# A change to a kernel

A Trainium2 kernel in raw Bass. Each change is traced through the code before it is run; then its result is given, and at the end why.

## The inputs

The reference program's inputs, by name, type and shape:

~~~text
L0_attn_x: float32 [16, 256, 128]
L0_attn_Wq: float32 [128, 128]
L0_attn_bq: float32 [128]
L0_attn_Wk: float32 [128, 32]
L0_attn_bk: float32 [32]
L0_attn_Wv: float32 [128, 32]
L0_attn_bv: float32 [32]
L0_attn_Wo: float32 [128, 128]
L0_attn_bo: float32 [128]
L0_attn_g1: float32 [128]
L0_attn_b1: float32 [128]
L0_attn_Wf1: float32 [128, 512]
L0_attn_bf1: float32 [512]
L0_attn_Wf2: float32 [512, 128]
L0_attn_bf2: float32 [128]
L0_attn_g2: float32 [128]
L0_attn_b2: float32 [128]
L0_ffn_gate_w: float32 [8, 128]
L0_ffn_w1: float32 [8, 448, 128]
L0_ffn_w2: float32 [8, 128, 448]
L0_ffn_w3: float32 [8, 448, 128]
~~~

## The kernel

This version passes the check below. Parts that the changes do not touch are left out, as marked.

~~~python
from contextlib import ExitStack
import numpy as np
import concourse.bass as bass
from concourse import mybir
P = 128
B, T, D = 16, 256, 128
NTOK = B * T
NT = NTOK // P
TPB = T // P
NH, NKV, HD = 16, 4, 8
G = NH // NKV
WIN = 32
NBLK = T // WIN
KW = 2 * WIN
DFF = 512
FC = DFF // P
E, FE = 8, 448
# ... lines 18 to 24 stand in the diff
VW = NKV * HD + NKV
NEG = -1e30
def layer(nc, x, wqkv, bqkv, wo, bo, g1, b1, g2, b2, wf1, bf1, wf2, bf2, gate, w1, w3, w2,
          ident, cosf, sinf, maskadd, qmask, vmask, tri, rev, tilegrid, xs, ys, out):
    F32, BF16, I32 = mybir.dt.float32, mybir.dt.bfloat16, mybir.dt.int32
    ALU, ACT, AX = mybir.AluOpType, mybir.ActivationFunctionType, mybir.AxisListType
    ds = bass.ds
    ctx = ExitStack()
    with ctx:
# ... lines 34 to 39 left out
        x1_sb = sb("x1_sb", [P, NT, D])
        h2T_sb = sb("h2T_sb", [P, NTOK])
        w1_sb = sb("w1_sb", [P, E * ESTRIDE])
        w3_sb = sb("w3_sb", [P, E * ESTRIDE])
        w2_sb = sb("w2_sb", [FP, E * ESTRIDE])
        wqkv_sb = sb("wqkv_sb", [P, 192])
        bqkv_sb = sb("bqkv_sb", [P, 192])
        wo_sb = sb("wo_sb", [P, D])
        bo_sb = sb("bo_sb", [P, D])
        bf2_sb = sb("bf2_sb", [P, D])
        wf1_sb = sb("wf1_sb", [P, DFF])
        wf2_sb = sb("wf2_sb", [P, FC, D])
        cols_sb = sb("cols_sb", [P, 4 + FC])
        gate_sb = sb("gate_sb", [P, E])
        ident_sb = sb("ident_sb", [P, P])
        identb_sb = sb("identb_sb", [P, P], BF16)
        maskb_sb = sb("maskb_sb", [P, NBLK * KW], BF16)
# ... lines 57 to 99 left out
        mult = sb("mult", [P, NT, 2])
# ... lines 101 to 103 left out
        te = sb("te", [P, SLOT_TILES], I32)
        past = table(SLOT_TILES * 7)
        hbuf = sb("hbuf", [P, TPB, D])
        hT = sb("hT", [P, T])
        qkb = sb("qkb", [P, TPB, 160])
        vb = sb("vb", [P, TPB, G, 32])
        ra = sb("ra", [P, TPB, 160])
        rb = sb("rb", [P, TPB, 160])
        qr = sb("qr", [P, TPB, P])
        kr = sb("kr", [P, TPB, G, 32])
        kT = sb("kT", [P, 2, WIN + T])
        qbd = sb("qbd", [P, 2, NBLK, NKV, WIN])
        vt = sb("vt", [P, T])
        vbd = sb("vbd", [P, 2, NBLK + 1, VW])
        rmax = sb("rmax", [P, G, NBLK])
        S = sb("S", [P, G, NBLK * KW])
        pT = arena.rearrange("p (b n g q) -> p b n g q", b=2, n=2 * NBLK, g=G)
        rsum = sb("rsum", [P, NBLK, NKV])
        on = sb("on", [P, T])
        outT = sb("outT", [P, T])
# ... lines 124 to 127 left out
        h2 = sb("h2", [P, TPB, D])
        xstage = sb("xstage", [P, TPB, D])
        istage = sb("istage", [P, TPB, 2], I32)
        xsb = sb("xsb", [P, 2, D])
        xsT = sb("xsT", [P, 2, P])
        act1 = sb("act1", [P, 2, FE])
        inter = sb("inter", [P, 2, FE])
        iT = xnT[0:FP]
        ysb = sb("ysb", [P, 2, D])
        gT = arena.rearrange("p (b c n) -> p b c n", b=2, c=FC)
        gidx = sb("gidx", [P, 2, 8], I32)
# ... lines 139 to 144 stand in the diff
        xs_zeroed = sem("xs_zeroed")
        stats_a, aggr_a, rstd_a, var_a = sem("stats_a"), sem("aggr_a"), sem("rstd_a"), sem("var_a")
        xn_ready, stats_b, aggr_b, rstd_b, var_b = (sem("xn_ready"), sem("stats_b"), sem("aggr_b"),
                                                    sem("rstd_b"), sem("var_b"))
# ... lines 149 to 155 left out
        h_ready, hT_psum, hT_ready, qkv_psum, qkv_biased = (sem("h_ready"), sem("hT_psum"), sem("hT_ready"),
                                                            sem("qkv_psum"), sem("qkv_biased"))
        rope_parts, rope_ready, heads_psum, kT_ready, qbd_ready = (sem("rope_parts"), sem("rope_ready"),
                                                                   sem("heads_psum"), sem("kT_ready"), sem("qbd_ready"))
        vt_ready, vbd_ready, scores_psum, rowmax_ready, shifted = (sem("vt_ready"), sem("vbd_ready"),
                                                                   sem("scores_psum"), sem("rowmax_ready"), sem("shifted"))
        exp_ready, pT_ready, pv_psum, rsum_ready, pv_normed = (sem("exp_ready"), sem("pT_ready"), sem("pv_psum"),
                                                               sem("rsum_ready"), sem("pv_normed"))
        outT_ready, wo_psum, x1_ready, stats_2, aggr_2, var_2, rstd_2 = (
            sem("outT_ready"), sem("wo_psum"), sem("x1_ready"), sem("stats_2"), sem("aggr_2"), sem("var_2"), sem("rstd_2"))
        h2_ready, h2T_psum, h2T_ready = sem("h2_ready"), sem("h2T_psum"), sem("h2T_ready")
        staged, scattered = sem("staged"), [sem(f"scattered{i}") for i in range(TPB)]
        slots_in = [sem(f"slots_in{i}") for i in range(2)]
        xsT_psum, xsT_ready, h1_psum, h3_psum = sem("xsT_psum"), sem("xsT_ready"), sem("h1_psum"), sem("h3_psum")
        silu_ready, inter_ready, iT_psum, iT_ready = sem("silu_ready"), sem("inter_ready"), sem("iT_psum"), sem("iT_ready")
        y_psum, y_ready, y_stored = sem("y_psum"), sem("y_ready"), [sem(f"y_stored{i}") for i in range(2)]
# ... lines 172 to 175 left out
        g1c, b1c, g2c, b2c = (cols_sb[:, i:i + 1] for i in range(4))
# ... lines 177 to 189 left out
        def exists(b):
            return not isinstance(b, int) or 0 <= b < B
        def some(n):
            return not isinstance(n, int) or n > 0
        block = ctx.enter_context(nc.Block())
        @block.sync
        def _(sp):
            xv = x.rearrange("(t p) d -> p t d", p=P)
            for i in range(2):
                half = slice(i * NT // 2, (i + 1) * NT // 2)
                sp.dma_start(x_sb[:, half, :], xv[:, half, :]).then_inc(x_in[i], 16)
# ... lines 201 to 206 left out
            for dst, src in small:
                sp.dma_start(dst, src).then_inc(small_in, 16)
            sp.wait_ge(zeros_set, 1)
            xz = xs.rearrange("(p r) d -> p (r d)", p=P)
            for r0 in range(0, SLOT_TILES, 8):
                n = min(8, SLOT_TILES - r0) * D
                sp.dma_start(xz[:, r0 * D:r0 * D + n], zero_sb[:, 0:n]).then_inc(xs_zeroed, 16)
            for dst, src in ((w1_sb, w1), (w3_sb, w3), (w2_sb, w2)):
                sp.dma_start(dst, src).then_inc(weights_in, 16)
            for p in range(TPB):
                sp.wait_ge(scattered[p], 2 * 16 * B)
            def load_slots(j, p, first=False):
                if not first:
                    sp.wait_ge(xsT_psum, j - 1)
                sp.dma_start(xsb[:, p, :], xs[ds(j * P, P), :]).then_inc(slots_in[p], 16)
            def store_rows(j, p):
                sp.wait_ge(y_ready, j + 1)
# ... lines 224 to 236 stand in the diff
                for p in range(2):
                    sp.wait_ge(combined, 2 * i + p + 1)
                    sp.dma_start(ov[:, ds((2 * i + p) * 4, 4), :], osb[:, p]).then_inc(stored[p], 16)
            for p in range(2):
                sp.wait_ge(stored[p], 16 * GROUPS_A // 2)
        @block.gpsimd
        def _(pool):
# ... lines 244 to 256 left out
            def group_a2(g, p):
# ... lines 258 to 262 left out
                nc.gpsimd.tensor_copy(mu2_sb[:, ds(g * 4, 4)], mvB[:, p, :, 0]).then_inc(rstd_b, 1)
# ... lines 264 to 275 left out
            def rope(b):
                pool.wait_ge(qkv_biased, b + 1)
# ... lines 278 to 283 left out
                nc.gpsimd.tensor_tensor(r4[:, :, 1, :], q4[:, :, 0, :], s4[:, :, 1, :], ALU.mult).then_inc(rope_parts, 1)
# ... lines 285 to 298 left out
            def scatter(b):
                for t in range(TPB):
                    if some(b):
                        pool.wait_ge(scattered[t], 2 * 16 * b)
                    nc.gpsimd.tensor_copy(xstage[:, t, :], xn_sb[:, ds(b * TPB + t, 1), :].rearrange("p a d -> p (a d)"))
                    nc.gpsimd.tensor_copy(istage[:, t, :],
                                          slot[:, ds(b * TPB + t, 1), :].rearrange("p a d -> p (a d)")).then_inc(staged, 1)
                    wait_apart_pool("staged", staged, b * TPB + t + 1)
                    for c in range(2):
# ... lines 308 to 328 stand in the diff
            pool.wait_ge(x1_ready, B)
            flat = "p t d -> p (t d)"
            nc.gpsimd.tensor_tensor(x_sb.rearrange(flat), x_sb.rearrange(flat), x1_sb.rearrange(flat),
                                    ALU.add).then_inc(resid_part, 1)
            pool.wait_ge(resid_part, 1)
            nc.gpsimd.tensor_tensor(x_sb, x_sb, bc(bf2_sb.rearrange("p (a d) -> p a d", a=1), [P, NT, D]),
                                    ALU.add).then_inc(resid_ready, 1)
            for p in range(2):
                pool.wait_ge(y_stored[p], 16 * ((SLOT_TILES + 1 - p) // 2))
            def gather(i, p, first):
# ... lines 339 to 341 left out
                nc.gpsimd.tensor_copy(gidx[:, p, :], slot[:, ds(4 * i, 4), :].rearrange("p t c -> p (t c)")).then_inc(gidx_ready, 1)
# ... lines 343 to 353 left out
        def _(dve):
# ... lines 355 to 395 left out
            def keep_scores(g, p):
                dve.wait_ge(gate_psum, g + 1)
                nc.vector.tensor_copy(sc[:, ds(4 * g, 4), :].rearrange("p t e -> p (t e)"),
                                      bank[2 + p][:, 0:4 * E]).then_inc(gate_kept, 1)
# ... lines 400 to 473 left out
            nc.vector.tensor_scalar(te, tef, float(ESTRIDE), None, ALU.mult).then_inc(experts_ready, 1)
# ... lines 475 to 478 left out
            nc.vector.reciprocal(mult, mult).then_inc(mult_ready, 1)
            def h_of(b):
                if some(b):
                    dve.wait_ge(hT_psum, b)
                for t in range(TPB):
                    row = ds(b * TPB + t, 1)
                    last = nc.vector.tensor_scalar(
                        hbuf[:, t, :], xn_sb[:, row, :].rearrange("p a d -> p (a d)"),
                        mu2_sb[:, row], rs2_sb[:, row], ALU.subtract, ALU.mult)
                last.then_inc(h_ready, 1)
            def bias(b):
                dve.wait_ge(qkv_psum, b + 1)
# ... lines 491 to 497 stand in the diff
                    last = nc.vector.tensor_tensor(
                        vb[:, t], bc(src[:, t, 160:192].rearrange("p (a c) -> p a c", a=1), [P, G, 32]),
                        bc(bqkv_sb[:, 160:192].rearrange("p (a c) -> p a c", a=1), [P, G, 32]), ALU.add)
                last.then_inc(qkv_biased, 1)
            def values_T(b):
# ... lines 503 to 509 stand in the diff
                    dve.wait_ge(pv_psum, b - 1)
                nc.vector.tensor_tensor(
                    vbd[:, p, 1:NBLK + 1, 0:NKV * HD], vt.rearrange("p (n c) -> p n c", n=NBLK),
# ... lines 513 to 519 stand in the diff
                if some(b):
                    dve.wait_ge(pT_ready, G * b + g - (G - 1))
                nc.vector.tensor_tensor(S[:, g, :].rearrange("p (n k) -> p n k", k=KW), src,
                                        bc(rmax[:, g, :].rearrange("p (n a) -> p n a", a=1), [P, NBLK, KW]),
                                        ALU.subtract).then_inc(shifted, 1)
            def weights_T(b, p, g):
                dve.wait_ge(exp_ready, G * b + g + 1)
                if some(b - 1):
                    dve.wait_ge(pv_psum, b - 1)
# ... lines 529 to 535 stand in the diff
                    on.rearrange("p (n h d) -> p n h d", h=NKV, d=HD),
                    pv[:, :, 0:NKV * HD].rearrange("p n (h d) -> p n h d", d=HD),
                    bc(rsum.rearrange("p n (h a) -> p n h a", a=1), [P, NBLK, NKV, HD]), ALU.mult).then_inc(pv_normed, 1)
                dve.wait_ge(pv_normed, b + 1)
                nc.vector.transpose(outT, on).then_inc(outT_ready, 1)
# ... lines 541 to 547 stand in the diff
                    last = nc.vector.bn_stats(st2[:, t, :], x1_sb[:, ds(b * TPB + t, 1), :].rearrange("p a d -> p (a d)"))
                last.then_inc(stats_2, 1)
                if some(b):
                    dve.wait_ge(h2_ready, b)
                wait_apart_dve("stats_2", stats_2, b + 1)
                for t in range(TPB):
                    nc.vector.bn_aggr(mv2[:, t, :], st2[:, t, :]).then_inc(aggr_2, 1)
            def h2_of(b):
                dve.wait_ge(rstd_2, b + 1)
                if some(b):
                    dve.wait_ge(h2T_psum, b)
                for t in range(TPB):
                    last = nc.vector.tensor_scalar(
# ... lines 561 to 592 stand in the diff
            dve.wait_ge(consts_set, 2)
            h_of(0)
# ... lines 595 to 636 stand in the diff
                for c in range(2):
                    for t in range(4):
                        last = nc.vector.scalar_tensor_tensor(
                            osb[:, p, t, :], grow[:, p, 2 * t + c, :],
                            mult[:, ds(4 * i + t, 1), :].rearrange("p a c -> p (a c)")[:, c:c + 1],
                            osb[:, p, t, :], ALU.mult, ALU.add)
# ... lines 643 to 653 left out
        def _(act):
            act.dma_start(maskb_sb, maskadd).then_inc(mask_in, 16)
            def keep_xn(g, p):
                act.wait_ge(xn_ready, g + 1)
                nc.scalar.activation(xn_sb[:, ds(4 * g, 4), :].rearrange("p t d -> p (t d)"),
                                     xnst[:, p].rearrange("p t d -> p (t d)"), ACT.Copy).then_inc(xn_kept, 1)
            def take_xnT(g, p, first):
# ... lines 661 to 663 left out
                nc.scalar.activation(xnT[:, p, :], bank[p], ACT.Copy).then_inc(xnT_ready, 1)
# ... lines 665 to 672 left out
            nc.scalar.activation(dist, dist, ACT.Exp, scale=-1.0).then_inc(route_exp, 1)
            act.wait_ge(small_in, 16 * N_SMALL)
            def take_hT(b):
# ... lines 676 to 768 stand in the diff
            with act.Fori(1, GROUPS_A // 2) as i:
                for p in range(2):
                    gelu(2 * i + p, p, False)
        @block.tensor
        def _(pe):
            def transpose_xn(g, p, first):
# ... lines 775 to 806 left out
            nc.tensor.matmul(bank[6][:, 256:512], ones_sb, flat, start=True, stop=True).then_inc(ranks_psum, 1)
            def transpose_h(b):
                pe.wait_ge(h_ready, b + 1)
# ... lines 810 to 978 stand in the diff
                if not first:
# ... lines 980 to 986 stand in the diff
            for p in range(2):
                up(p + 1, False)
                down(p, p, True)
            with pe.Fori(1, GROUPS_A // 2 - 1) as i:
# ... lines 991 to 997 left out
def constants():
    f32 = np.float32
    p = np.arange(P)
    half = HD // 2
# ... lines 1002 to 1020 left out
def laid_out(i):
    def rows(v):
        return np.broadcast_to(v, (P, v.shape[0]))
    heads = (NKV, G, HD)
# ... lines 1025 to 1064 left out
~~~

## The check

Each version is built for the chip and then run in the instruction-level simulator with its race detector on. The run must end, and the outputs must be finite and agree with the reference within bounds. A version can fail by a data race, a semaphore race, a deadlock, NaN or inf, wrong values, a read of memory that it has not written, or a refusal by the build. The simulator fills memory that was never written with NaN and refuses most reads of bytes that still belong to an earlier tile.

## Change 1, to the kernel above

~~~diff
--- before.py
+++ after.py
@@ -18,7 +18,10 @@
 EC = 4
 FP = FE // EC
 ESTRIDE = 512
-SLOT_TILES = (2 * NTOK + E * (P - 1)) // P
+LEAD = 4
+TILES = 6
+SLOT_TILES = TILES * (B - LEAD)
+assert SLOT_TILES >= (2 * NTOK + E * (P - 1)) // P
 EPS = 1e-5
 JITTER2 = 0.02
 GROUPS_A = NT // 4
@@ -139,6 +142,8 @@
         grow = S.rearrange("p g (a d) -> p (g a) d", d=D).rearrange("p (b n) d -> p b n d", b=2)
         osb = zero_sb.rearrange("p (b t d) -> p b t d", b=2, t=4)
         bank = [ctx.enter_context(nc.psum_tensor(f"bank{i}", [P, 512], F32))[:] for i in range(8)]
+        qkv_bank, turn_bank = bank[2], bank[3]
+        h1_bank, h3_bank, iT_bank, y_bank = bank[4:8]
         small_in, x_in, weights_in = sem("small_in"), [sem(f"x_in{i}") for i in range(2)], sem("weights_in")
         mask_in = sem("mask_in")
         zeros_set, pool_consts, consts_set = sem("zeros_set"), sem("pool_consts"), sem("consts_set")
@@ -224,13 +229,12 @@
                 sp.dma_start(ys[ds(j * P, P), :], ysb[:, p, :]).then_inc(y_stored[p], 16)
             load_slots(0, 0, first=True)
             load_slots(1, 1, first=True)
-            load_slots(2, 0)
-            with sp.Fori(0, (SLOT_TILES - 3) // 2) as i:
+            with sp.Fori(0, (SLOT_TILES - 2) // 2) as i:
+                load_slots(2 * i + 2, 0)
+                store_rows(2 * i, 0)
                 load_slots(2 * i + 3, 1)
-                store_rows(2 * i, 0)
-                load_slots(2 * i + 4, 0)
                 store_rows(2 * i + 1, 1)
-            for j in range(SLOT_TILES - 3, SLOT_TILES):
+            for j in range(SLOT_TILES - 2, SLOT_TILES):
                 store_rows(j, j % 2)
             ov = out.rearrange("(t p) d -> p t d", p=P)
             with sp.Fori(0, GROUPS_A // 2) as i:
@@ -308,21 +312,21 @@
                         nc.gpsimd.indirect_dma_start(
                             xs, bass.IndirectOffsetOnAxis(ap=istage[:, t, c:c + 1], axis=0), xstage[:, t, :], None
                         ).then_inc(scattered[t], 16)
-            def step(k):
+            def step(k, scatters=0):
                 if exists(k - 2):
                     rstd2_of(k - 2)
                 if exists(k + 2):
                     rope(k + 2)
-                if exists(k):
-                    scatter(k)
+                for b in range(scatters * k, scatters * (k + 1) if scatters else 0):
+                    scatter(b)
             pool.wait_ge(xn_kept, GROUPS_A)
             rope(0)
             rope(1)
             pool.wait_ge(slots_ready, 1)
             pool.wait_ge(xs_zeroed, 16 * ((SLOT_TILES + 7) // 8))
-            for k in range(3):
-                step(k)
-            with pool.Fori(3, B - 3) as k:
+            for k in range(LEAD):
+                step(k, scatters=B // LEAD)
+            with pool.Fori(LEAD, B - 3) as k:
                 step(k)
             for k in range(B - 3, B + 2):
                 step(k)
@@ -491,7 +495,7 @@
                 if some(b):
                     dve.wait_ge(rope_ready, b)
                     dve.wait_ge(heads_psum, b)
-                src = bank[4][:, 0:TPB * 192].rearrange("p (t c) -> p t c", t=TPB)
+                src = qkv_bank[:, 0:TPB * 192].rearrange("p (t c) -> p t c", t=TPB)
                 nc.vector.tensor_tensor(qkb, src[:, :, 0:160],
                                         bc(bqkv_sb[:, 0:160].rearrange("p (a c) -> p a c", a=1), [P, TPB, 160]), ALU.add)
                 for t in range(TPB):
@@ -503,7 +507,7 @@
                 dve.wait_ge(heads_psum, b + 1)
                 if some(b):
                     dve.wait_ge(vbd_ready, b)
-                nc.vector.transpose(vt, bank[6][:, 0:T]).then_inc(vt_ready, 1)
+                nc.vector.transpose(vt, qkv_bank[:, 0:T]).then_inc(vt_ready, 1)
             def values(b, p):
                 dve.wait_ge(vt_ready, b + 1)
                 if some(b - 1):
@@ -513,7 +517,7 @@
                     bc(vmask_sb[:, 0:NKV * HD].rearrange("p (a c) -> p a c", a=1), [P, NBLK, NKV * HD]),
                     ALU.mult).then_inc(vbd_ready, 1)
             def shift(b, g):
-                src = bank[g].rearrange("p (n k) -> p n k", k=KW)
+                src = bank[g % 2].rearrange("p (n k) -> p n k", k=KW)
                 dve.wait_ge(scores_psum, G * b + g + 1)
                 nc.vector.tensor_reduce(rmax[:, g, :], src, AX.X, ALU.max).then_inc(rowmax_ready, 1)
                 dve.wait_ge(rowmax_ready, G * b + g + 1)
@@ -529,7 +533,7 @@
                 nc.vector.transpose(pT[:, p, :, g, :], S[:, g, :].rearrange("p (n q) -> p n q", q=WIN)).then_inc(pT_ready, 1)
             def norm(b):
                 dve.wait_ge(pv_psum, b + 1)
-                pv = bank[7][:, 0:NBLK * VW].rearrange("p (n c) -> p n c", c=VW)
+                pv = turn_bank[:, 0:NBLK * VW].rearrange("p (n c) -> p n c", c=VW)
                 nc.vector.reciprocal(rsum, pv[:, :, NKV * HD:VW]).then_inc(rsum_ready, 1)
                 dve.wait_ge(rsum_ready, b + 1)
                 nc.vector.tensor_tensor(
@@ -541,7 +545,7 @@
             def residual(b):
                 dve.wait_ge(wo_psum, b + 1)
                 rows = ds(b * TPB, TPB)
-                nc.vector.tensor_tensor(x1_sb[:, rows, :], bank[6][:, T:2 * T].rearrange("p (t d) -> p t d", t=TPB),
+                nc.vector.tensor_tensor(x1_sb[:, rows, :], qkv_bank[:, T:2 * T].rearrange("p (t d) -> p t d", t=TPB),
                                         x1_sb[:, rows, :], ALU.add).then_inc(x1_ready, 1)
                 wait_apart_dve("x1_ready", x1_ready, b + 1)
                 for t in range(TPB):
@@ -561,32 +565,65 @@
                         h2[:, t, :], x1_sb[:, ds(b * TPB + t, 1), :].rearrange("p a d -> p (a d)"),
                         mv2[:, t, 0:1], rstd2[:, t:t + 1], ALU.subtract, ALU.mult)
                 last.then_inc(h2_ready, 1)
-            def step(k, p):
+            def gated(j, p):
+                dve.wait_ge(h3_psum, j + 1)
+                dve.wait_ge(silu_ready, j + 1)
+                if some(j - 1):
+                    dve.wait_ge(iT_psum, j - 1)
+                nc.vector.tensor_tensor(inter[:, p, :], h3_bank[:, 0:FE], act1[:, p, :], ALU.mult).then_inc(inter_ready, 1)
+            def inter_T(j, p):
+                dve.wait_ge(iT_psum, j + 1)
+                if some(j - 1):
+                    dve.wait_ge(y_psum, j - 1)
+                nc.vector.tensor_copy(iT[:, p, :], iT_bank[0:FP, :]).then_inc(iT_ready, 1)
+            def step(k, p, j=None):
+                def tile_gated(i):
+                    if j is not None:
+                        gated(j + i, i % 2)
+                def tile_T(i):
+                    if j is not None:
+                        inter_T(j + i, i % 2)
                 if exists(k - 2):
                     norm(k - 2)
-                if exists(k):
-                    values(k, p)
-                    shift(k, 0)
-                    shift(k, 1)
-                    weights_T(k, p, 0)
-                if exists(k - 2):
-                    residual(k - 2)
-                if exists(k):
-                    shift(k, 2)
-                    weights_T(k, p, 1)
-                if exists(k + 2):
-                    bias(k + 2)
-                if exists(k + 1):
-                    values_T(k + 1)
+                tile_gated(0)
+                if exists(k - 1):
+                    weights_T(k - 1, 1 - p, 0)
+                    weights_T(k - 1, 1 - p, 1)
+                tile_T(0)
                 if exists(k + 3):
                     h_of(k + 3)
                 if exists(k):
+                    shift(k, 0)
+                tile_gated(1)
+                if exists(k + 1):
+                    values_T(k + 1)
+                if exists(k - 1):
+                    weights_T(k - 1, 1 - p, 2)
+                tile_T(1)
+                if exists(k):
+                    shift(k, 1)
+                tile_gated(2)
+                if exists(k + 2):
+                    bias(k + 2)
+                if exists(k - 1):
+                    weights_T(k - 1, 1 - p, 3)
+                tile_T(2)
+                if exists(k):
+                    shift(k, 2)
+                tile_gated(3)
+                if exists(k - 2):
+                    residual(k - 2)
+                tile_T(3)
+                if exists(k):
                     shift(k, 3)
-                    weights_T(k, p, 2)
+                tile_gated(4)
                 if exists(k - 2):
                     h2_of(k - 2)
-                if exists(k):
-                    weights_T(k, p, 3)
+                tile_T(4)
+                tile_gated(5)
+                if exists(k + 1):
+                    values(k + 1, 1 - p)
+                tile_T(5)
             dve.wait_ge(xn_kept, GROUPS_A)
             dve.wait_ge(rstd_b, GROUPS_A)
             dve.wait_ge(xb_kept, GROUPS_A)
@@ -595,42 +632,24 @@
             h_of(1)
             bias(0)
             h_of(2)
+            values_T(0)
             bias(1)
-            values_T(0)
-            for k in range(3):
+            values(0, 0)
+            for k in range(LEAD):
                 step(k, k % 2)
-            with dve.Fori(0, (B - 6) // 2) as i:
-                step(2 * i + 3, 1)
-                step(2 * i + 4, 0)
-            for k in range(B - 3, B + 2):
+            step(LEAD, LEAD % 2, 0)
+            with dve.Fori(0, (B - 4 - LEAD) // 2) as i:
+                step(2 * i + LEAD + 1, (LEAD + 1) % 2, (2 * i + 1) * TILES)
+                step(2 * i + LEAD + 2, LEAD % 2, (2 * i + 2) * TILES)
+            for k in range(B - 3, B):
+                step(k, k % 2, (k - LEAD) * TILES)
+            for k in range(B, B + 2):
                 step(k, k % 2)
-            def gated(j, p, first):
-                dve.wait_ge(h3_psum, j + 1)
-                dve.wait_ge(silu_ready, j + 1)
-                if not first:
-                    dve.wait_ge(iT_psum, j - 1)
-                nc.vector.tensor_tensor(inter[:, p, :], bank[2 + p][:, 0:FE], act1[:, p, :], ALU.mult).then_inc(inter_ready, 1)
-            def inter_T(j, p, first):
-                dve.wait_ge(iT_psum, j + 1)
-                if not first:
-                    dve.wait_ge(y_psum, j - 1)
-                nc.vector.tensor_copy(iT[:, p, :], bank[4 + p][0:FP, :]).then_inc(iT_ready, 1)
-            gated(0, 0, True)
-            gated(1, 1, True)
-            inter_T(0, 0, True)
-            gated(2, 0, False)
-            inter_T(1, 1, True)
-            with dve.Fori(0, (SLOT_TILES - 3) // 2) as i:
-                gated(2 * i + 3, 1, False)
-                inter_T(2 * i + 2, 0, False)
-                gated(2 * i + 4, 0, False)
-                inter_T(2 * i + 3, 1, False)
-            inter_T(SLOT_TILES - 1, 0, False)
             def finish(i, p, first):
                 dve.wait_ge(down_psum, i + 1)
                 if not first:
                     dve.wait_ge(stored[p], 8 * (i - p))
-                nc.vector.tensor_tensor(osb[:, p], bank[4 + p].rearrange("p (t d) -> p t d", t=4),
+                nc.vector.tensor_tensor(osb[:, p], bank[p].rearrange("p (t d) -> p t d", t=4),
                                         x_sb[:, ds(4 * i, 4), :], ALU.add).then_inc(ff_added, 1)
                 dve.wait_ge(ff_added, i + 1)
                 dve.wait_ge(gathered[p], 64 * (i - p) + 128)
@@ -676,93 +695,85 @@
                 act.wait_ge(hT_psum, b + 1)
                 if some(b):
                     act.wait_ge(qkv_psum, b)
-                nc.scalar.activation(hT, bank[7][:, T:2 * T], ACT.Identity, bias=b1c, scale=g1c).then_inc(hT_ready, 1)
+                nc.scalar.activation(hT, turn_bank[:, T:2 * T], ACT.Identity, bias=b1c, scale=g1c).then_inc(hT_ready, 1)
             def take_h2T(b):
                 act.wait_ge(h2T_psum, b + 1)
-                nc.scalar.activation(h2T_sb[:, ds(b * T, T)], bank[7][:, 0:T], ACT.Identity, bias=b2c, scale=g2c
+                nc.scalar.activation(h2T_sb[:, ds(b * T, T)], turn_bank[:, 0:T], ACT.Identity, bias=b2c, scale=g2c
                                      ).then_inc(h2T_ready, 1)
             def take_keys(b, p):
                 act.wait_ge(heads_psum, b + 1)
                 if some(b - 1):
                     act.wait_ge(scores_psum, G * (b - 1))
-                nc.scalar.activation(kT[:, p, WIN:WIN + T], bank[5][:, T:2 * T], ACT.Copy).then_inc(kT_ready, 1)
+                nc.scalar.activation(kT[:, p, WIN:WIN + T], turn_bank[:, T:2 * T], ACT.Copy).then_inc(kT_ready, 1)
             def take_queries(b, p):
                 for h in range(NKV):
-                    last = nc.scalar.activation(qbd[:, p, :, h, :], bank[5][:, 0:T].rearrange("p (n q) -> p n q", q=WIN),
+                    last = nc.scalar.activation(qbd[:, p, :, h, :], turn_bank[:, 0:T].rearrange("p (n q) -> p n q", q=WIN),
                                                 ACT.Copy, scale=qmask_sb[:, h:h + 1])
                 last.then_inc(qbd_ready, 1)
             def exps(b, g):
                 act.wait_ge(shifted, G * b + g + 1)
                 nc.scalar.activation(S[:, g, :], S[:, g, :], ACT.Exp).then_inc(exp_ready, 1)
-            def step(k, p):
-                if exists(k):
-                    for g in range(3):
-                        exps(k, g)
+            def take_xsT(j, p):
+                act.wait_ge(xsT_psum, j + 1)
+                if some(j - 1):
+                    act.wait_ge(h3_psum, j - 1)
+                nc.scalar.activation(xsT[:, p, :], y_bank[:, D:D + P], ACT.Copy).then_inc(xsT_ready, 1)
+            def silu(j, p):
+                act.wait_ge(h1_psum, j + 1)
+                if some(j - 1):
+                    act.wait_ge(inter_ready, j - 1)
+                nc.scalar.activation(act1[:, p, :], h1_bank[:, 0:FE], ACT.Silu).then_inc(silu_ready, 1)
+            def take_y(j, p):
+                act.wait_ge(y_psum, j + 1)
+                if some(j - 1):
+                    act.wait_ge(y_stored[p], 8 * (j - p))
+                nc.scalar.activation(ysb[:, p, :], y_bank[:, 0:D], ACT.Copy).then_inc(y_ready, 1)
+            def step(k, p, j=None):
+                def tile(i):
+                    if j is not None:
+                        silu(j + i, i % 2)
+                        if some(j + i):
+                            take_y(j + i - 1, 1 - i % 2)
+                        if not (isinstance(j, int) and j + i + 1 == SLOT_TILES):
+                            take_xsT(j + i + 1, 1 - i % 2)
+                tile(0)
                 if exists(k + 1):
                     take_keys(k + 1, 1 - p)
+                    take_queries(k + 1, 1 - p)
+                for i in range(1, 4):
+                    tile(i)
                 if exists(k + 3):
                     take_hT(k + 3)
                 if exists(k - 3):
                     take_h2T(k - 3)
-                if exists(k + 1):
-                    take_queries(k + 1, 1 - p)
+                tile(4)
+                tile(5)
                 if exists(k):
-                    exps(k, 3)
+                    for g in range(G):
+                        exps(k, g)
             take_hT(0)
             take_hT(1)
-            take_hT(2)
             take_keys(0, 0)
             take_queries(0, 0)
-            for k in range(3):
+            take_hT(2)
+            for k in range(LEAD):
                 step(k, k % 2)
-            with act.Fori(0, (B - 6) // 2) as i:
-                step(2 * i + 3, 1)
-                step(2 * i + 4, 0)
-            for k in range(B - 3, B + 3):
+            take_xsT(0, 0)
+            step(LEAD, LEAD % 2, 0)
+            with act.Fori(0, (B - 4 - LEAD) // 2) as i:
+                step(2 * i + LEAD + 1, (LEAD + 1) % 2, (2 * i + 1) * TILES)
+                step(2 * i + LEAD + 2, LEAD % 2, (2 * i + 2) * TILES)
+            for k in range(B - 3, B):
+                step(k, k % 2, (k - LEAD) * TILES)
+            take_y(SLOT_TILES - 1, 1)
+            for k in range(B, B + 3):
                 step(k, k % 2)
-            def take_xsT(j, p, first):
-                act.wait_ge(xsT_psum, j + 1)
-                if not first:
-                    act.wait_ge(h3_psum, j - 1)
-                nc.scalar.activation(xsT[:, p, :], bank[7][:, 0:P], ACT.Copy).then_inc(xsT_ready, 1)
-            def silu(j, p, first):
-                act.wait_ge(h1_psum, j + 1)
-                if not first:
-                    act.wait_ge(inter_ready, j - 1)
-                nc.scalar.activation(act1[:, p, :], bank[p][:, 0:FE], ACT.Silu).then_inc(silu_ready, 1)
-            def take_y(j, p, first):
-                act.wait_ge(y_psum, j + 1)
-                if not first:
-                    act.wait_ge(y_stored[p], 8 * (j - p))
-                nc.scalar.activation(ysb[:, p, :], bank[6][:, 0:D], ACT.Copy).then_inc(y_ready, 1)
-            def mstep(j, p, early=False):
-                silu(j + 1, 1 - p, early)
-                take_y(j - 1, 1 - p, early)
-                take_xsT(j + 2, p, False)
-            take_xsT(0, 0, True)
-            take_xsT(1, 1, True)
-            silu(0, 0, True)
-            silu(1, 1, True)
-            take_xsT(2, 0, False)
-            silu(2, 0, False)
-            take_y(0, 0, True)
-            take_xsT(3, 1, False)
-            silu(3, 1, False)
-            take_y(1, 1, True)
-            take_xsT(4, 0, False)
-            with act.Fori(1, (SLOT_TILES - 3) // 2) as i:
-                mstep(2 * i + 1, 1)
-                mstep(2 * i + 2, 0)
-            n = SLOT_TILES - 1
-            silu(n, n % 2, False)
-            for j in (n - 2, n - 1, n):
-                take_y(j, j % 2, False)
             def gelu(i, p, first):
                 for c in range(FC):
                     act.wait_ge(up_psum, FC * i + c + 1)
                     if not first:
                         act.wait_ge(down_psum, i - 1)
-                    nc.scalar.activation(gT[:, p, c, :], bank[c], ACT.Gelu, bias=cols_sb[:, 4 + c:5 + c]
+                    nc.scalar.activation(gT[:, p, c, :], bank[4 + c], ACT.Gelu, bias=cols_sb[:, 4 + c:5 + c]
                                          ).then_inc(gelu_ready, 1)
             for p in range(2):
                 gelu(p, p, True)
@@ -810,169 +821,193 @@
                 if some(b):
                     pe.wait_ge(hT_ready, b)
                 for t in range(TPB):
-                    last = nc.tensor.transpose(bank[7][:, T + t * P:T + (t + 1) * P], hbuf[:, t, :], ident_sb)
+                    last = nc.tensor.transpose(turn_bank[:, T + t * P:T + (t + 1) * P], hbuf[:, t, :], ident_sb)
                 last.then_inc(hT_psum, 1)
             def qkv(b):
                 pe.wait_ge(hT_ready, b + 1)
                 if some(b):
                     pe.wait_ge(qkv_biased, b)
-                for t in range(TPB):
-                    last = nc.tensor.matmul(bank[4][:, t * 192:(t + 1) * 192], hT[:, t * P:(t + 1) * P], wqkv_sb,
+                    pe.wait_ge(vt_ready, b)
+                if some(b - 4):
+                    pe.wait_ge(x1_ready, b - 4)
+                for t in range(TPB):
+                    last = nc.tensor.matmul(qkv_bank[:, t * 192:(t + 1) * 192], hT[:, t * P:(t + 1) * P], wqkv_sb,
                                             start=True, stop=True)
                 last.then_inc(qkv_psum, 1)
-            def heads(b):
+            def heads(b, hT_out):
                 pe.wait_ge(qkv_biased, b + 1)
                 pe.wait_ge(rope_ready, b + 1)
-                if some(b):
-                    pe.wait_ge(kT_ready, b)
-                    pe.wait_ge(qbd_ready, b)
-                    pe.wait_ge(vt_ready, b)
+                pe.wait_ge(hT_ready, hT_out)
                 if some(b - 2):
-                    pe.wait_ge(x1_ready, b - 2)
+                    pe.wait_ge(pv_normed, b - 2)
+                if some(b - 3):
+                    pe.wait_ge(x1_ready, b - 3)
                 for t in range(TPB):
                     cols = slice(t * P, (t + 1) * P)
-                    nc.tensor.transpose(bank[5][:, cols], qr[:, t, :], ident_sb)
-                    nc.tensor.transpose(bank[5][:, T + t * P:T + (t + 1) * P], kr[:, t].rearrange("p g c -> p (g c)"), ident_sb)
-                    last = nc.tensor.transpose(bank[6][:, cols], vb[:, t].rearrange("p g c -> p (g c)"), ident_sb)
+                    nc.tensor.transpose(turn_bank[:, cols], qr[:, t, :], ident_sb)
+                    nc.tensor.transpose(turn_bank[:, T + t * P:T + (t + 1) * P], kr[:, t].rearrange("p g c -> p (g c)"), ident_sb)
+                    last = nc.tensor.transpose(qkv_bank[:, cols], vb[:, t].rearrange("p g c -> p (g c)"), ident_sb)
                 last.then_inc(heads_psum, 1)
-            def scores(b, p, groups):
-                pe.wait_ge(qbd_ready, b + 1)
-                pe.wait_ge(kT_ready, b + 1)
-                for g in groups:
-                    if some(b):
-                        pe.wait_ge(shifted, G * b + g - (G - 1))
-                    nc.tensor.matmul(bank[g], identb_sb, maskb_sb, start=True, stop=False)
-                    rows = slice(g * 32, (g + 1) * 32)
-                    for n in range(NBLK):
-                        last = nc.tensor.matmul(bank[g][:, n * KW:(n + 1) * KW], qbd[rows, p, n].rearrange("p h q -> p (h q)"),
-                                                kT[rows, p, n * WIN:n * WIN + KW], start=False, stop=(n == NBLK - 1))
-                    last.then_inc(scores_psum, 1)
+            def scores(b, p, g):
+                if g == 0:
+                    pe.wait_ge(qbd_ready, b + 1)
+                    pe.wait_ge(kT_ready, b + 1)
+                if some(G * b + g - 1):
+                    pe.wait_ge(shifted, G * b + g - 1)
+                nc.tensor.matmul(bank[g % 2], identb_sb, maskb_sb, start=True, stop=False)
+                rows = slice(g * 32, (g + 1) * 32)
+                for n in range(NBLK):
+                    last = nc.tensor.matmul(bank[g % 2][:, n * KW:(n + 1) * KW], qbd[rows, p, n].rearrange("p h q -> p (h q)"),
+                                            kT[rows, p, n * WIN:n * WIN + KW], start=False, stop=(n == NBLK - 1))
+                last.then_inc(scores_psum, 1)
             def transpose_h2(b):
                 pe.wait_ge(h2_ready, b + 1)
                 if some(b):
                     pe.wait_ge(h2T_ready, b)
                 for t in range(TPB):
-                    last = nc.tensor.transpose(bank[7][:, t * P:(t + 1) * P], h2[:, t, :], ident_sb)
+                    last = nc.tensor.transpose(turn_bank[:, t * P:(t + 1) * P], h2[:, t, :], ident_sb)
                 last.then_inc(h2T_psum, 1)
-            def attend(b, p, hT_out, h2T_out):
-                pe.wait_ge(pT_ready, G * b + G)
-                pe.wait_ge(vbd_ready, b + 1)
-                pe.wait_ge(hT_ready, hT_out)
-                if some(h2T_out):
-                    pe.wait_ge(h2T_ready, h2T_out)
-                for n in range(NBLK):
-                    for half in range(2):
-                        last = nc.tensor.matmul(bank[7][:, n * VW:(n + 1) * VW],
-                                                pT[:, p, 2 * n + half].rearrange("p g q -> p (g q)"),
-                                                vbd[:, p, n + half, :], start=(half == 0), stop=(half == 1))
-                last.then_inc(pv_psum, 1)
-            def project(b, vt_out):
+            def attend(b, p, half, hT_out, h2T_out):
+                if half == 0:
+                    pe.wait_ge(pT_ready, G * b + G)
+                    pe.wait_ge(vbd_ready, b + 1)
+                    pe.wait_ge(hT_ready, hT_out)
+                    if some(h2T_out):
+                        pe.wait_ge(h2T_ready, h2T_out)
+                for n in range(half * NBLK // 2, (half + 1) * NBLK // 2):
+                    for i in range(2):
+                        last = nc.tensor.matmul(turn_bank[:, n * VW:(n + 1) * VW],
+                                                pT[:, p, 2 * n + i].rearrange("p g q -> p (g q)"),
+                                                vbd[:, p, n + i, :], start=(i == 0), stop=(i == 1))
+                if half == 1:
+                    last.then_inc(pv_psum, 1)
+            def project(b, qkv_out, vt_out):
                 pe.wait_ge(outT_ready, b + 1)
+                pe.wait_ge(qkv_biased, qkv_out)
                 pe.wait_ge(vt_ready, vt_out)
                 if some(b):
                     pe.wait_ge(x1_ready, b)
                 for t in range(TPB):
-                    last = nc.tensor.matmul(bank[6][:, T + t * P:T + (t + 1) * P], outT[:, t * P:(t + 1) * P], wo_sb,
+                    last = nc.tensor.matmul(qkv_bank[:, T + t * P:T + (t + 1) * P], outT[:, t * P:(t + 1) * P], wo_sb,
                                             start=True, stop=True)
                 last.then_inc(wo_psum, 1)
-            def step(k, p):
+            def expert_of(j):
+                return pe.value_load(te[0:1, ds(j, 1)], min_val=0, max_val=(E - 1) * ESTRIDE)
+            def transpose_xs(j, p):
+                pe.wait_ge(slots_in[p], 8 * (j - p) + 16)
+                if some(j):
+                    pe.wait_ge(xsT_ready, j)
+                if some(j - 1):
+                    pe.wait_ge(y_ready, j - 1)
+                nc.tensor.transpose(y_bank[:, D:D + P], xsb[:, p, :], ident_sb).then_inc(xsT_psum, 1)
+            def up_products(j, p):
+                at = expert_of(j)
+                pe.wait_ge(xsT_ready, j + 1)
+                if some(j):
+                    pe.wait_ge(silu_ready, j)
+                    pe.wait_ge(inter_ready, j)
+                nc.tensor.matmul(h1_bank[:, 0:FE], xsT[:, p, :], w1_sb[:, ds(at, FE)], start=True, stop=True).then_inc(h1_psum, 1)
+                nc.tensor.matmul(h3_bank[:, 0:FE], xsT[:, p, :], w3_sb[:, ds(at, FE)], start=True, stop=True).then_inc(h3_psum, 1)
+            def transpose_inter(j, p):
+                pe.wait_ge(inter_ready, j + 1)
+                if some(j):
+                    pe.wait_ge(iT_ready, j)
+                for c in range(EC):
+                    last = nc.tensor.transpose(iT_bank[0:FP, c * P:(c + 1) * P], inter[:, p, c * FP:(c + 1) * FP], ident_sb)
+                last.then_inc(iT_psum, 1)
+            def down_product(j, p, xsT_out):
+                at = expert_of(j)
+                pe.wait_ge(iT_ready, j + 1)
+                pe.wait_ge(xsT_ready, xsT_out)
+                if some(j):
+                    pe.wait_ge(y_ready, j)
+                for c in range(EC):
+                    last = nc.tensor.matmul(y_bank[:, 0:D], iT[:, p, c * P:(c + 1) * P], w2_sb[:, ds(at + c * P, P)],
+                                            start=(c == 0), stop=(c == EC - 1))
+                last.then_inc(y_psum, 1)
+            def step(k, p, j=None):
+                def tile_up(i):
+                    if j is not None:
+                        up_products(j + i, i % 2)
+                        if some(j + i):
+                            down_product(j + i - 1, 1 - i % 2, j + i + 1)
+                def tile_T(i):
+                    if j is not None:
+                        transpose_inter(j + i, i % 2)
+                        if not (isinstance(j, int) and j + i + 1 == SLOT_TILES):
+                            transpose_xs(j + i + 1, 1 - i % 2)
+                hT_out = k + 4 if exists(k + 3) else B
+                tile_up(0)
                 if exists(k):
-                    scores(k, p, (0, 1))
-                if exists(k - 2):
-                    project(k - 2, k + 1 if exists(k) else B)
+                    scores(k, p, 0)
+                tile_T(0)
+                if exists(k + 1):
+                    heads(k + 1, k + 3 if exists(k + 2) else B)
+                tile_up(1)
                 if exists(k):
-                    scores(k, p, (2,))
+                    scores(k, p, 1)
+                tile_T(1)
                 if exists(k + 2):
                     qkv(k + 2)
+                tile_up(2)
+                if exists(k):
+                    scores(k, p, 2)
+                tile_T(2)
+                if exists(k - 2):
+                    project(k - 2, k + 3 if exists(k + 2) else B, k + 2 if exists(k + 1) else B)
+                tile_up(3)
+                if exists(k):
+                    scores(k, p, 3)
+                tile_T(3)
                 if exists(k + 1):
-                    heads(k + 1)
-                if exists(k - 2):
+                    pe.wait_ge(kT_ready, k + 2)
+                    pe.wait_ge(qbd_ready, k + 2)
+                elif exists(k - 2):
                     pe.wait_ge(pv_normed, k - 1)
                 if exists(k - 3):
                     transpose_h2(k - 3)
                 if exists(k + 3):
                     transpose_h(k + 3)
-                if exists(k):
-                    scores(k, p, (3,))
+                tile_up(4)
                 if exists(k - 1):
-                    attend(k - 1, 1 - p, k + 4 if exists(k + 3) else B, k - 2)
+                    attend(k - 1, 1 - p, 0, hT_out, k - 2)
+                tile_T(4)
+                tile_up(5)
+                if exists(k - 1):
+                    attend(k - 1, 1 - p, 1, hT_out, k - 2)
+                tile_T(5)
             pe.wait_ge(mask_in, 16)
             transpose_h(0)
             qkv(0)
             transpose_h(1)
+            heads(0, 2)
             qkv(1)
+            pe.wait_ge(kT_ready, 1)
+            pe.wait_ge(qbd_ready, 1)
             transpose_h(2)
-            heads(0)
-            for k in range(3):
+            for k in range(LEAD):
                 step(k, k % 2)
-            with pe.Fori(0, (B - 6) // 2) as i:
-                step(2 * i + 3, 1)
-                step(2 * i + 4, 0)
-            for k in range(B - 3, B + 3):
-                step(k, k % 2)
-            pe.wait_ge(shifted, G * B)
-            pe.wait_ge(x1_ready, B)
-            pe.wait_ge(h2T_ready, B)
             pe.wait_ge(experts_ready, 1)
             pe.wait_ge(weights_in, 48)
-            def expert_of(j):
-                return pe.value_load(te[0:1, ds(j, 1)], min_val=0, max_val=(E - 1) * ESTRIDE)
-            def transpose_xs(j, p, first):
-                pe.wait_ge(slots_in[p], 8 * (j - p) + 16)
-                pe.wait_ge(xsT_ready, j)
-                nc.tensor.transpose(bank[7][:, 0:P], xsb[:, p, :], ident_sb).then_inc(xsT_psum, 1)
-            def up_products(j, p, first):
-                at = expert_of(j)
-                pe.wait_ge(xsT_ready, j + 1)
-                if not first:
-                    pe.wait_ge(silu_ready, j - 1)
-                    pe.wait_ge(inter_ready, j - 1)
-                nc.tensor.matmul(bank[p][:, 0:FE], xsT[:, p, :], w1_sb[:, ds(at, FE)], start=True, stop=True).then_inc(h1_psum, 1)
-                nc.tensor.matmul(bank[2 + p][:, 0:FE], xsT[:, p, :], w3_sb[:, ds(at, FE)], start=True, stop=True).then_inc(h3_psum, 1)
-            def transpose_inter(j, p, first):
-                pe.wait_ge(inter_ready, j + 1)
-                if not first:
-                    pe.wait_ge(iT_ready, j - 1)
-                for c in range(EC):
-                    last = nc.tensor.transpose(bank[4 + p][0:FP, c * P:(c + 1) * P], inter[:, p, c * FP:(c + 1) * FP], ident_sb)
-                last.then_inc(iT_psum, 1)
-            def down_product(j, p):
-                at = expert_of(j)
-                pe.wait_ge(iT_ready, j + 1)
-                pe.wait_ge(y_ready, j)
-                for c in range(EC):
-                    last = nc.tensor.matmul(bank[6][:, 0:D], iT[:, p, c * P:(c + 1) * P], w2_sb[:, ds(at + c * P, P)],
-                                            start=(c == 0), stop=(c == EC - 1))
-                last.then_inc(y_psum, 1)
-            def mstep(j, p, early=False):
-                up_products(j + 1, 1 - p, False)
-                down_product(j - 1, 1 - p)
-                transpose_inter(j, p, early)
-                transpose_xs(j + 2, p, False)
-            transpose_xs(0, 0, True)
-            transpose_xs(1, 1, True)
-            up_products(0, 0, True)
-            up_products(1, 1, True)
-            transpose_inter(0, 0, True)
-            transpose_xs(2, 0, False)
-            mstep(1, 1, early=True)
-            mstep(2, 0)
-            with pe.Fori(1, (SLOT_TILES - 3) // 2) as i:
-                mstep(2 * i + 1, 1)
-                mstep(2 * i + 2, 0)
-            n = SLOT_TILES - 1
-            up_products(n, n % 2, False)
-            down_product(n - 2, n % 2)
-            transpose_inter(n - 1, 1 - n % 2, False)
-            down_product(n - 1, 1 - n % 2)
-            transpose_inter(n, n % 2, False)
-            down_product(n, n % 2)
+            transpose_xs(0, 0)
+            step(LEAD, LEAD % 2, 0)
+            with pe.Fori(0, (B - 4 - LEAD) // 2) as i:
+                step(2 * i + LEAD + 1, (LEAD + 1) % 2, (2 * i + 1) * TILES)
+                step(2 * i + LEAD + 2, LEAD % 2, (2 * i + 2) * TILES)
+            for k in range(B - 3, B):
+                step(k, k % 2, (k - LEAD) * TILES)
+            down_product(SLOT_TILES - 1, 1, SLOT_TILES)
+            for k in range(B, B + 3):
+                step(k, k % 2)
             pe.wait_ge(y_ready, SLOT_TILES)
+            pe.wait_ge(h2T_ready, B)
+            pe.wait_ge(x1_ready, B)
+            pe.wait_ge(shifted, G * B)
             def up(i, first):
                 for c in range(FC):
                     if not first:
                         pe.wait_ge(gelu_ready, FC * i + c - (FC - 1))
-                    nc.tensor.matmul(bank[c], wf1_sb[:, c * P:(c + 1) * P], h2T_sb[:, ds(i * 512, 512)],
+                    nc.tensor.matmul(bank[4 + c], wf1_sb[:, c * P:(c + 1) * P], h2T_sb[:, ds(i * 512, 512)],
                                      start=True, stop=True).then_inc(up_psum, 1)
             def down(i, p, first):
                 pe.wait_ge(gelu_ready, FC * i + FC)
@@ -980,7 +1015,7 @@
                     pe.wait_ge(ff_added, i - 1)
                 for t in range(4):
                     for c in range(FC):
-                        last = nc.tensor.matmul(bank[4 + p][:, t * D:(t + 1) * D], gT[:, p, c, t * P:(t + 1) * P],
+                        last = nc.tensor.matmul(bank[p][:, t * D:(t + 1) * D], gT[:, p, c, t * P:(t + 1) * P],
                                                 wf2_sb[:, c, :], start=(c == 0), stop=(c == FC - 1))
                 last.then_inc(down_psum, 1)
             up(0, True)
~~~

### Trace

1. The hunks in order.
- Constants: LEAD=4, TILES=6, SLOT_TILES from 71 to 72.
- Bank names: `qkv_bank`=2, `turn_bank`=3, `h1_bank`..`y_bank`=4..7; scores fold to `bank[g % 2]`.
- SP: loop of loads and stores.
- Pool: all scatters go into steps 0..3.
- DVE: new banks, `gated`/`inter_T` inside `step`, `finish` from `bank[p]`.
- ACT: new banks, tile work inside `step`, gelu from `bank[4 + c]`.
- PE: new waits, expert tiles inside `step`, up into banks 4..7, down into 0..1.

2. Constants. 6*12 = 72, and (8192+1016)//128 = 71, so the assert holds. The zeroing loop runs r0=0..64 with n=8 * D each: 9 DMAs, matching `16 * ((SLOT_TILES + 7) // 8)`. The 36 stores per slot match Pool's `(SLOT_TILES + 1 - p) // 2` = 36 for both p. The host code that shapes xs, ys and tilegrid is left out. SBUF growth is a few bytes.

3. SP. Fori(0,35): i=0 loads 2, stores 0, loads 3, stores 1; i=34 loads 70 and 71, stores 68 and 69; the tail stores 70 and 71. Load j waits `xsT_psum` j-1, so tile j-2 has left its slot. Can a store block a load that PE needs first? Store 2i needs `take_y(2i)`, hence `down_product(2i)`, which follows `up_products(2i+1)`; load 2i+1 was issued one trip earlier. No cycle. One DMA is in flight per `slots_in[p]`, and `take_y(j)` waits `y_stored[p]` 8*(j-p) before slot reuse, so counts are unambiguous.

4. Pool. Step 0 scatters 0..3, step 3 scatters 12..15; `scattered[t]` >= 32*b keeps staging single. Step 3 also needs `residual(1)` and `bias(5)`, both DVE step 3, before any tile, so SP's wait for 512 can be met before PE's step 4. Fori(4,13) plus 13..17 covers all k.

5. Prologue. PE: `transpose_h(0)`, `qkv(0)`, `transpose_h(1)`, `heads(0, 2)`, `qkv(1)`, keys and queries waits, `transpose_h(2)`. DVE puts `values_T(0)` before `bias(1)`; `qkv(1)` needs `vt_ready` 1, so the swap is needed and present. ACT takes hT 0, 1, keys 0, then hT 2. Nothing circles. Banks 2 and 3 held gate scores; `keep_scores` precedes `h_of(0)` on DVE and PE waits `h_ready`.

6. Bank 3, a middle step k. Does `heads(k+1)` overwrite something unread? Earlier contents are hT(k+2) and pv(k-2): it waits `hT_ready` k+3 and `pv_normed` b-2 = k-1, covering both. `transpose_h2(k-3)` and `transpose_h(k+3)` come after `kT_ready`/`qbd_ready` k+2. ACT's `take_hT` precedes its `take_h2T`, so it starts reading after PE's second transpose. `attend(k-1)` waits `hT_ready` k+4 and `h2T_ready` k-2. The PSUM page of the Trainium skill makes any two engines in one bank and quadrant a collision even at disjoint columns; these waits keep whole-bank exclusion. The two attend halves have only banks 4..7 writes between them, and each n finishes its own start/stop pair.

7. Bank 3 at the ends. k=1: `heads(2)` has no pv yet. k=2: `pv_normed` 1, `norm(0)` in DVE step 2. k=15, 16, 17 use `pv_normed` 14, 15, 16 for norm(13), (14), (15), exactly the last attend each time. k=18: `transpose_h2(15)` waits `h2T_ready` 15. Closed.

8. Bank 2. `heads(k+1)` waits `qkv_biased` k+2 and `x1_ready` k-2, i.e. residual(k-3). `qkv(k+2)` waits `vt_ready` k+2. `project(k-2)` waits `qkv_biased` k+3 and `vt_ready` k+2. The next heads waits residual(k-2). First case: project(0) is in step 2, and heads(4) in step 3 waits `x1_ready` 1. No unread data is lost.

9. Scores. `scores(b,g)` waits `shifted` 4b+g-1, the shift two groups back in the same bank. Shift(k,3) needs `pT_ready` 4k, given by `weights_T(k-1,3)`, which the new order issues before it. pT slots: `weights_T(k-1)` waits `pv_psum` k-2, attend(k-3), same parity. vbd: `values(k+1)` at the end of step k waits `pv_psum` k, attend(k-1), whose second half follows `tile_up(5)`; DVE has already issued gated(5) and inter_T(4), so PE can reach it.

10. Tiles. PE order is up(j), down(j-1), T(j), xs(j+1). Bank 7 holds y and xsT: down(j-1) waits `xsT_ready` j+1 and `y_ready` j-1; xs(j+1) waits `y_ready` j, so take_y(j-1) has finished. ACT order silu(j), take_y(j-1), take_xsT(j+1) matches. Banks 4 and 5: up(j) waits `silu_ready` j and `inter_ready` j. Bank 6: T(j) waits `iT_ready` j. Buffers xsT, act1, inter and iT wait on `h3_psum`, `inter_ready`, `iT_psum` and `y_psum` j-1.

11. Do the interleaved queues deadlock? Step 4, j=0: gated(0) follows norm(2); T(0) needs only that. PE's T(1) needs gated(1), after shift(4,0), whose scores are already issued. project(2) needs bias(6), after gated(2), and `up_products(2)` precedes project. down(3) in `tile_up(4)` needs inter_T(3), after residual(2), whose project is earlier. ACT's `take_keys` needs heads after T(0); `take_hT(7)` needs transposes after T(3); both sit there. exps(4) feed only step 5. Every wait points backwards.

12. Tile indices. Step 4 gives 0..5; the loop i=0..3 gives k=5..12, tiles 6..53; k=13..15 give 54..71. Tile 72 is skipped by the int test; `take_y(71,1)` and `down_product(71, 1, 72)` follow, and 72 `take_xsT` calls make `xsT_ready` reach 72. Parity i%2 holds because 6 is even.

13. Aliases and feed-forward. iT is xnT, finished with the gate matmuls that DVE waited on. grow is S: Pool waits `x1_ready` B, after weights_T(15) on DVE. Before up, PE waits `y_ready` 72, `h2T_ready`, `x1_ready` and `shifted` 64, and had waited `inter_ready` 72 and `iT_ready` 72: banks 0, 1 and 4..7 are free. `te` is guarded by `experts_ready`, the weights by `weights_in` 48. PE now emits 72 or so `value_load` calls unrolled; their register lifetime is not printed, and the Trainium skill does not say.

14. Forecast. No fault follows from the printed lines. The riskiest new access is `heads` writing bank 3 over pv and hT, closed by `pe.wait_ge(pv_normed, b - 2)` and `pe.wait_ge(hT_ready, hT_out)`. Register pressure and a missed ordering in left-out lines remain the residual risks; a pass is expected.

Verdict before the run: it passes the check (chance of passing: 82 in 100).

### Result

The version passed the check.

## Why change 1 passed

A near version deadlocked:

~~~text
DeadlockException: Deadlock detected!
simulate(): machine quiescent with 27 timeline(s) still parked — deadlock:
  core 0 I-1357: parked on SemWait { wait: SyncWait { sync_type: semaphore, id: 139, ant_name: Some("heads_psum"), wait_mode: sem_ge_imm, wait_value: Some(1), wait_reg: None }, receive_overhead_ns: 7 }
  core 0 I-2702: parked on SemWait { wait: SyncWait { sync_type: semaphore, id: 139, ant_name: Some("heads_psum"), wait_mode: sem_ge_imm, wait_value: Some(1), wait_reg: None }, receive_overhead_ns: 8 }
[cut]
~~~

From that version to this one (the hunks that bear on the fault; 5 others are left out):

~~~diff
--- before.py
+++ after.py
@@ -596,6 +596,6 @@
                     shift(k, 0)
                 tile_gated(1)
-                if exists(k + 2):
-                    bias(k + 2)
+                if exists(k + 1):
+                    values_T(k + 1)
                 if exists(k - 1):
                     weights_T(k - 1, 1 - p, 2)
@@ -633,6 +633,6 @@
             bias(0)
             h_of(2)
+            values_T(0)
             bias(1)
-            values_T(0)
             values(0, 0)
             for k in range(LEAD):
@@ -828,6 +828,5 @@
                 if some(b):
                     pe.wait_ge(qkv_biased, b)
-                if some(b - 1):
-                    pe.wait_ge(vt_ready, b - 1)
+                    pe.wait_ge(vt_ready, b)
                 if some(b - 4):
                     pe.wait_ge(x1_ready, b - 4)
@@ -836,11 +835,12 @@
                                             start=True, stop=True)
                 last.then_inc(qkv_psum, 1)
-            def heads(b, qkv_out, hT_out):
-                pe.wait_ge(qkv_biased, qkv_out)
+            def heads(b, hT_out):
+                pe.wait_ge(qkv_biased, b + 1)
                 pe.wait_ge(rope_ready, b + 1)
                 pe.wait_ge(hT_ready, hT_out)
                 if some(b - 2):
                     pe.wait_ge(pv_normed, b - 2)
-                    pe.wait_ge(x1_ready, b - 2)
+                if some(b - 3):
+                    pe.wait_ge(x1_ready, b - 3)
                 for t in range(TPB):
                     cols = slice(t * P, (t + 1) * P)
@@ -937,5 +937,4 @@
                         if not (isinstance(j, int) and j + i + 1 == SLOT_TILES):
                             transpose_xs(j + i + 1, 1 - i % 2)
-                qkv_out = k + 3 if exists(k + 2) else B
                 hT_out = k + 4 if exists(k + 3) else B
                 tile_up(0)
@@ -943,18 +942,18 @@
                     scores(k, p, 0)
                 tile_T(0)
-                if exists(k + 2):
-                    qkv(k + 2)
+                if exists(k + 1):
+                    heads(k + 1, k + 3 if exists(k + 2) else B)
                 tile_up(1)
                 if exists(k):
                     scores(k, p, 1)
                 tile_T(1)
-                if exists(k - 2):
-                    project(k - 2, qkv_out)
+                if exists(k + 2):
+                    qkv(k + 2)
                 tile_up(2)
                 if exists(k):
                     scores(k, p, 2)
                 tile_T(2)
-                if exists(k + 1):
-                    heads(k + 1, qkv_out, k + 3 if exists(k + 2) else B)
+                if exists(k - 2):
+                    project(k - 2, k + 3 if exists(k + 2) else B, k + 2 if exists(k + 1) else B)
                 tile_up(3)
                 if exists(k):
@@ -982,9 +981,9 @@
             qkv(0)
             transpose_h(1)
+            heads(0, 2)
             qkv(1)
-            transpose_h(2)
-            heads(0, 2, 3)
             pe.wait_ge(kT_ready, 1)
             pe.wait_ge(qbd_ready, 1)
+            transpose_h(2)
             for k in range(LEAD):
                 step(k, k % 2)
~~~

The fragile point is bank 2. It holds the QKV products and, in overlapping columns, the transposed values that `heads` writes. `bias(b)` overwrites operands that `heads(b - 1)` reads, so it waits `heads_psum` at b. `heads` may therefore wait only for its own batch's bias: `pe.wait_ge(qkv_biased, b + 1)`.

In the near version PE issued `qkv(1)` first and then `heads(0, 2, 3)`, which waited `qkv_biased` at 2. The second increment comes from `bias(1)`, which waits `heads_psum` at 1, the increment that `heads(0)` would give. The message shows two instructions parked on `heads_psum` at 1. They are likely `bias(1)` on DVE and `take_keys(0)` on ACT; the message names neither engine. The old step had the same cycle: `heads(k + 1)` after `qkv(k + 2)`, waiting `qkv_biased` at k+3 (not run that far).

The passing version puts `heads` before `qkv`. Bank 2 is kept safe by `pe.wait_ge(vt_ready, b)` in `qkv`, and DVE issues `values_T(0)` before `bias(1)`, and `values_T(k + 1)` before `bias(k + 2)`, so that wait is met.

The deciding rule comes from the code: a wait must not depend on an increment issued behind it. The message confirms the semaphore and the value.

On a chip. No chip run of this version is shown, and a pass in the simulator leaves that open.

The trace in hindsight. The forecast was right. Steps 5 and 8 decide it: step 5 sets out the prologue with `heads(0, 2)` before `qkv(1)`, and step 8 gives `heads(k+1)` the wait `qkv_biased` k+2. Neither they nor step 11 cites `dve.wait_ge(heads_psum, b)` in `bias`, the other half of the near version's cycle, so "Nothing circles" is true but is not derived across that edge.

Step 5 on `keep_scores`, step 13 on the gate matmuls and step 2 on the host shapes rested on left-out lines. The pass settles step 13's doubt about the `value_load` calls for the build and the simulator.

To carry over. When two products are packed into one PSUM bank and their order on PE changes, follow each new consumer wait to its producer and read that producer's own waits, starting with the prologue: here `heads` may wait only for a bias that does not itself wait for that `heads`.
